# Causal multi-head attention followed by a gated feed-forward, with layer norms

A Trainium2 kernel in Tile, and a series of changes to it. Each change is traced through the code, then its result is given.

The attention part walks blocks of 512 queries, computes scores on TensorE after a separate pass for row maxima, takes the exponential on ScalarE, and gets the softmax sums from a ones column beside the values. Projection, layer norm and residual run as background generators that `Background` advances between score units or feed-forward chunks, and each block's result is stored in a DRAM tile `x1[j]`. The feed-forward then runs block by block, in one of two branches chosen by `flag`: split single-pass products if the weights survive rounding, plain fp32 otherwise. Tiles come from pools with a fixed number of slots per tag, and a tile's slot is released only after all its accessors. `manual_schedule(engines=ALL_ENGINES)` keeps each engine's instructions in the order in which the code writes them.

## The inputs

The reference program's inputs, by name, type and shape:

~~~text
L0_attn_x: float32 [1, 4096, 256]
L0_attn_w_attn: float32 [256, 768]
L0_attn_b_attn: float32 [768]
L0_attn_w_proj: float32 [256, 256]
L0_attn_b_proj: float32 [256]
L0_ffn_w1_w: float32 [1024, 256]
L0_ffn_w1_s: float32 [1024]
L0_ffn_w2_w: float32 [1024, 256]
L0_ffn_w2_s: float32 [1024]
L0_ffn_h1_w: float32 [1024, 1024]
L0_ffn_h1_s: float32 [1024]
L0_ffn_h2_w: float32 [1024, 1024]
L0_ffn_h2_s: float32 [1024]
L0_ffn_w3_w: float32 [256, 1024]
L0_ffn_w3_s: float32 [256]
~~~

## The kernel

This version passes the check below.

~~~python
from collections import deque
from contextlib import ExitStack
from itertools import chain, cycle
import concourse.bass as bass
import concourse.tile as tile
from concourse import mybir
from concourse._compat import with_exitstack
from concourse.masks import make_identity
F32 = mybir.dt.float32
F32R = mybir.dt.float32r
AF = mybir.ActivationFunctionType
ALU = mybir.AluOpType
AX = mybir.AxisListType
PSUM = bass.MemoryType.PSUM
P = 128
QB = 512
NT = QB // P
NEG = -1.0e30
EPS = 1e-5
LAG = 2
LEAD = 3
class Background:
    BESIDE = "beside"
    def __init__(self, beside=lambda: None):
        self.work = deque()
        self.beside = beside
    def piece(self, gen):
        done = next(gen, False)
        while done == self.BESIDE:
            self.beside()
            done = next(gen, False)
        return done
    def add(self, name, gen, size, first=False):
        self.work.insert(0 if first else len(self.work), [name, gen, size])
    def step(self):
        while self.work:
            head = self.work[0]
            head[2] = max(head[2] - 1, 0)
            if self.piece(head[1]) is not False:
                return
            self.work.popleft()
    def pace(self, left):
        for _ in range(-(-sum(size for *_, size in self.work) // left)):
            self.step()
    def finish(self, name=None):
        while self.work and (name is None or any(w[0] == name for w in self.work)):
            self.step()
@with_exitstack
def sandwich_kernel(
    ctx: ExitStack,
    tc: tile.TileContext,
    x: bass.AP,
    w_attn: bass.AP,
    b_attn: bass.AP,
    w_proj: bass.AP,
    b_proj: bass.AP,
    w1: bass.AP,
    w1_s: bass.AP,
    w2: bass.AP,
    w2_s: bass.AP,
    h1: bass.AP,
    h1_s: bass.AP,
    h2: bass.AP,
    h2_s: bass.AP,
    w3: bass.AP,
    w3_s: bass.AP,
    out: bass.AP,
):
    nc = tc.nc
    S, D = x.shape
    F = w1.shape[1]
    H = 16
    HD = D // H
    HW = 32
    VW = HD + 1
    G = H // 4
    NB = S // QB
    DC = D // P
    FC = F // P
    SCALE = HD ** -0.5
    const = ctx.enter_context(tc.tile_pool(name="const", bufs=1))
    xpool = ctx.enter_context(tc.tile_pool(name="xpool", bufs=3))
    scratch = ctx.enter_context(
        tc.tile_pool(name="scratch", bufs=1, space=bass.MemoryType.DRAM)
    )
    stat = ctx.enter_context(tc.tile_pool(name="stat", bufs=3))
    def rows(src, j):
        return src[j * QB : (j + 1) * QB, :].rearrange("(t p) d -> p t d", p=P)
    def load_block(j, src=x):
        t = xpool.tile([P, NT, D], F32, tag="x", name=f"x{j}")
        nc.sync.dma_start(out=t, in_=rows(src, j))
        return t
    x1 = [
        scratch.tile([QB, D], F32, tag=f"x1_{j}", name=f"x1_{j}") for j in range(NB)
    ]
    xb = {j: load_block(j) for j in range(2)}
    flag = ctx.enter_context(tc.tile_pool(name="flag", bufs=1)).tile(
        [1, 1], mybir.dt.int32, tag="flag", name="flag"
    )
    sources = {"w1": w1, "w2": w2, "h1": h1, "h2": h2, "w3": w3}
    rounded = {
        key: scratch.tile(list(src.shape), F32, tag=f"r_{key}", name=f"r_{key}")
        for key, src in sources.items()
    }
    ident = const.tile([P, P], F32, tag="ident", name="ident")
    make_identity(nc, ident)
    neghalf = const.tile([P, NT], F32, tag="neghalf", name="neghalf")
    nc.gpsimd.memset(neghalf, -0.5)
    def layernorm_stats(src, mv, t):
        st = stat.tile([P, nc.vector.BN_STATS_DIM], F32, tag="bn", name="bn")
        nc.vector.bn_stats(st, src)
        nc.vector.bn_aggr(mv[:, t, :], st)
    def mean_of(src, mv, t):
        junk = const.tile([P, D], F32, tag="junk", name="junk")
        nc.scalar.activation(
            junk, src, AF.Identity, scale=-1.0 / D, accum_out=mv[:, t, 0:1]
        )
    def spread_of(src, mv, t):
        junk = const.tile([P, D], F32, tag="junk", name="junk")
        nc.scalar.activation(
            junk, src, AF.Square, bias=mv[:, t, 0:1], accum_out=mv[:, t, 1:2]
        )
    def rstd_of(mv):
        ve = stat.tile([P, NT], F32, tag="ve", name="ve")
        nc.gpsimd.tensor_scalar(ve, mv[:, :, 1], 1.0 / D, EPS, ALU.mult, ALU.add)
        rstd = stat.tile([P, NT], F32, tag="rstd", name="rstd")
        nc.gpsimd.tensor_tensor(rstd, ve, neghalf, ALU.pow)
        return rstd
    def shift_and_scale(dst, src, mv, rstd, t, engine):
        engine.tensor_scalar(
            dst, src, mv[:, t, 0:1], rstd[:, t : t + 1], ALU.add, ALU.mult
        )
    def layernorm_rstd(mv):
        n = mv.shape[1]
        ve = stat.tile([P, n], F32, tag=f"ve{n}", name="ve")
        nc.vector.tensor_scalar_add(ve, mv[:, :, 1], EPS)
        rstd = stat.tile([P, n], F32, tag=f"rstd{n}", name="rstd")
        nc.gpsimd.tensor_tensor(rstd, ve, neghalf[:, 0:n], ALU.pow)
        return rstd
    def normalize(dst, src, mv, rstd, t, engine=nc.vector):
        engine.tensor_scalar(
            dst, src, mv[:, t, 0:1], rstd[:, t : t + 1], ALU.subtract, ALU.mult
        )
    pieces = ctx.enter_context(tc.tile_pool(name="pieces", bufs=1))
    def piece(tag, name, dtype=F32):
        return pieces.tile([P, QB], dtype, tag=tag, name=name)
    def weight_pieces(key, tags):
        return {
            (c, o): piece(tag, f"{key}_{c}_{o}", F32R) for (c, o), tag in tags.items()
        }
    spare = [f"{t}{i}" for t in ("wqk", "full", "hi", "lo") for i in range(2)]
    TAGS = {key: {(c, o): spare.pop(0) for c in range(DC) for o in range(2)} for key in ("w1", "w2")}
    for key, at in (("h1", 0), ("h2", FC)):
        TAGS[key] = {(c, o): f"k{at + c}_{o}" for o in range(2) for c in range(FC)}
    def load_pieces(src, tiles):
        for (c, o), t in tiles.items():
            nc.sync.dma_start(
                out=t.bitcast(F32), in_=src[c * P : (c + 1) * P, o * QB : (o + 1) * QB]
            )
    wp = const.tile([P, DC, D], F32, tag="wp", name="wp")
    bp = const.tile([P, D], F32, tag="bp", name="bp")
    weighed = [scratch.tile([G, P, QB], F32, tag=f"av_{j}", name=f"avd_{j}") for j in range(NB)]
    inverse = [scratch.tile([H, QB], F32, tag=f"inv_{j}", name=f"invd_{j}") for j in range(NB)]
    PREP, PROJECT, NORM = 26, 28, 12
    def project(j, room):
        last = j == NB - 1
        xj = load_block(j)
        sums = stat.tile([P, H * QB // P], F32, tag="sums", name=f"sums_{j}")
        heads = weighed[j].rearrange("g (h e) n -> (g h) e n", e=HW)
        nc.sync.dma_start(out=sums, in_=heads[:, HD, :].rearrange("h (a n) -> h a n", a=8))
        for _ in range(5 if 1 < j < NB - 1 else 3):
            yield True
        nc.vector.reciprocal(sums, sums)
        yield True
        nc.sync.dma_start(out=inverse[j].rearrange("h (a n) -> (h a) n", a=8), in_=sums)
        oT, inv = room.features(j)
        for c in range(DC):
            mine = slice(8 * c, 8 * (c + 1))
            nc.sync.dma_start(out=oT[:, c, :], in_=heads[mine, 0:HD, :])
            nc.sync.dma_start(
                out=inv[:, c, :],
                in_=inverse[j][mine, None, :].to_broadcast([8, HD, QB]),
            )
        for _ in range(4):
            yield True
        for c in range(DC):
            nc.gpsimd.tensor_tensor(oT[:, c, :], oT[:, c, :], inv[:, c, :], ALU.mult)
            yield True
        for _ in range(2):
            yield True
        y = room.tokens(j)
        mv = stat.tile([P, NT, 2], F32, tag="mv", name=f"mvy_{j}")
        for half in range(0, NT, 2):
            ps = room.bank(f"py_{j}_{half}").rearrange("p (t f) -> p t f", t=2)
            for t in range(2):
                for c in range(DC):
                    nc.tensor.matmul(
                        ps[:, t, :],
                        lhsT=oT[:, c, (half + t) * P : (half + t + 1) * P],
                        rhs=wp[:, c, :],
                        start=(c == 0),
                        stop=(c == DC - 1),
                    )
                yield Background.BESIDE
            if last:
                nc.vector.tensor_tensor(
                    y[:, half : half + 2, :],
                    ps,
                    bp[:, None, :].to_broadcast([P, 2, D]),
                    ALU.add,
                )
                for t in range(half, half + 2):
                    layernorm_stats(y[:, t, :], mv, t)
            else:
                nc.scalar.copy(y[:, half : half + 2, :], ps)
                nc.gpsimd.tensor_tensor(
                    y[:, half : half + 2, :],
                    y[:, half : half + 2, :],
                    bp[:, None, :].to_broadcast([P, 2, D]),
                    ALU.add,
                )
            yield True
        if not last:
            for t in range(NT):
                mean_of(y[:, t, :], mv, t)
                yield True
                spread_of(y[:, t, :], mv, t)
                yield True
        rstd = (layernorm_rstd if last else rstd_of)(mv)
        for t in range(NT):
            (normalize if last else shift_and_scale)(
                y[:, t, :], y[:, t, :], mv, rstd, t, nc.gpsimd
            )
            nc.gpsimd.tensor_tensor(y[:, t, :], y[:, t, :], xj[:, t, :], ALU.add)
            yield True
        nc.sync.dma_start(out=rows(x1[j], 0), in_=y)
        yield True
    def norm_block(j, room, done):
        xj = xb[j] = load_block(0, x1[j])
        for _ in range(3):
            yield True
        mv = stat.tile([P, NT, 2], F32, tag="mv", name=f"mvf_{j}")
        for t in range(NT):
            layernorm_stats(xj[:, t, :], mv, t)
            yield True
        rstd = layernorm_rstd(mv)
        xh = room.tokens(j)
        for t in range(NT):
            normalize(xh[:, t, :], xj[:, t, :], mv, rstd, t)
        yield True
        pts = [room.bank(f"ptf_{j}_{c}") for c in range(DC)]
        for c in range(DC):
            for t in range(NT):
                nc.tensor.transpose(
                    pts[c][:, t * P : (t + 1) * P], xh[:, t, c * P : (c + 1) * P], ident
                )
        done(pts)
        yield True
    ALL_ENGINES = {
        mybir.EngineType.PE,
        mybir.EngineType.Pool,
        mybir.EngineType.DVE,
        mybir.EngineType.Activation,
        mybir.EngineType.SP,
    }
    def load_scale(pool, src, tag):
        s = pool.tile([P, FC], F32, tag=tag, name=tag)
        nc.gpsimd.dma_start(out=s, in_=src.rearrange("(c p) -> p c", p=P))
        return s
    s1 = load_scale(const, w1_s, "s1")
    s2 = load_scale(const, w2_s, "s2")
    sh1 = load_scale(const, h1_s, "sh1")
    sh2 = load_scale(const, h2_s, "sh2")
    xT0 = [
        const.tile([P, DC, QB], F32R, tag=f"xT0{p}", name=f"xT0{p}") for p in "hl"
    ]
    with ExitStack() as actx:
        aw = actx.enter_context(tc.tile_pool(name="aw", bufs=1))
        kv = actx.enter_context(tc.tile_pool(name="kv", bufs=1))
        wk2 = actx.enter_context(tc.tile_pool(name="wk2", bufs=2))
        wk1 = actx.enter_context(tc.tile_pool(name="wk1", bufs=1))
        qp = actx.enter_context(tc.tile_pool(name="qp", bufs=3))
        ep = actx.enter_context(tc.tile_pool(name="ep", bufs=5))
        ps_s = actx.enter_context(tc.tile_pool(name="ps_s", bufs=2, space=PSUM))
        ps_av = actx.enter_context(tc.tile_pool(name="ps_av", bufs=1, space=PSUM))
        ps_m = actx.enter_context(tc.tile_pool(name="ps_m", bufs=3, space=PSUM))
        def bank(name):
            return ps_m.tile([P, 512], F32, tag="m", name=name)
        def two_banks(name):
            return ps_s.tile([P, 2, QB], F32, tag="s", name=name)
        class Room:
            def bank(self, name):
                return two_banks(name)[:, 0, :]
            def features(self, j):
                return [wk1.tile([P, DC, QB], F32, tag=t, name=f"{t}o_{j}") for t in ("o", "T")]
            def tokens(self, j):
                return wk1.tile([P, NT, D], F32, tag="y", name=f"y_{j}")
        wqk = [piece(f"wqk{d}", f"wqk{d}") for d in range(DC)]
        for d in range(DC):
            nc.scalar.dma_start(out=wqk[d], in_=w_attn[d * P : (d + 1) * P, 0 : 2 * D])
        wv = aw.tile([P, DC, D], F32, tag="wv", name="wv")
        nc.scalar.dma_start(
            out=wv, in_=w_attn[:, 2 * D : 3 * D].rearrange("(c p) f -> p c f", p=P)
        )
        bv = aw.tile([P, DC], F32, tag="bv", name="bv")
        nc.scalar.dma_start(out=bv, in_=b_attn[2 * D : 3 * D].rearrange("(c p) -> p c", p=P))
        bqk = aw.tile([P, 2 * DC], F32, tag="bqk", name="bqk")
        nc.scalar.dma_start(out=bqk, in_=b_attn[0 : 2 * D].rearrange("(s p) -> p s", p=P))
        nc.vector.tensor_scalar(bqk[:, 0:DC], bqk[:, 0:DC], SCALE, None, ALU.mult)
        two = aw.tile([P, 2], F32, tag="two", name="two")
        nc.vector.tensor_reduce(
            two,
            ident.rearrange("p (i pr e) -> p pr i e", i=2, pr=2)[:, :, :, 0:2],
            AX.XY,
            ALU.add,
        )
        identr = aw.tile([P, P], F32R, tag="identr", name="identr")
        nc.vector.tensor_copy(identr, ident)
        ones = [aw.tile([P, P], F32R, tag=f"ones{pr}", name=f"ones{pr}") for pr in range(2)]
        for pr in range(2):
            nc.vector.tensor_copy(ones[pr], two[:, pr : pr + 1].to_broadcast([P, P]))
        nc.scalar.dma_start(out=wp, in_=w_proj.rearrange("(c p) f -> p c f", p=P))
        nc.scalar.dma_start(out=bp, in_=b_proj.partition_broadcast(P))
        mask = aw.tile([P, QB], F32, tag="mask", name="mask")
        nc.gpsimd.memset(mask, 0.0)
        nc.gpsimd.affine_select(
            out=mask[:, QB - P : QB],
            in_=mask[:, QB - P : QB],
            compare_op=ALU.is_ge,
            fill=NEG,
            base=0,
            pattern=[[-1, P]],
            channel_multiplier=1,
        )
        vb, qT, mT = [], {}, {}
        halves_of = {
            (s, j): scratch.tile([H, 2, 2, HD, QB], F32, tag=f"{s}_{j}", name=f"{s}_{j}")
            for s in "kq"
            for j in range(NB)
        }
        def features(j, s, c, engine):
            i = "qk".index(s)
            ps = two_banks(f"p{s}_{j}_{c}")[:, 0, :]
            for d in range(DC):
                nc.tensor.matmul(
                    ps,
                    lhsT=wqk[d][:, i * D + c * P : i * D + (c + 1) * P],
                    rhs=xTs[j][:, d, :],
                    start=(d == 0),
                    stop=(d == DC - 1),
                )
                yield Background.BESIDE
            full = piece(f"full{c % 2}", f"full{s}_{j}_{c}")
            nc.scalar.activation(
                full,
                ps,
                AF.Identity,
                bias=bqk[:, i * DC + c : i * DC + c + 1],
                scale=1.0 if i else SCALE,
            )
            hi = piece(f"hi{c % 2}", f"hi{s}_{j}_{c}")
            engine.tensor_copy(hi.bitcast(F32R), full)
            lo = piece(f"lo{c % 2}", f"lo{s}_{j}_{c}")
            engine.tensor_tensor(lo.bitcast(F32R), full, hi.bitcast(F32R), ALU.subtract)
            for half, part in enumerate((hi, lo)):
                for d in range(2):
                    at = (d, half) if i else (half, d)
                    nc.sync.dma_start(
                        out=halves_of[s, j][8 * c : 8 * (c + 1), at[0], at[1]], in_=part
                    )
        def load_rows(tag, name, key, j, h):
            t = (piece if key == "k" else query)(tag, name, F32R)
            nc.sync.dma_start(
                out=t.bitcast(F32),
                in_=halves_of[key, j][h : h + 2].rearrange("h a b d n -> (h a b d) n"),
            )
            return t
        def query(tag, name, dtype):
            return qp.tile([P, QB], dtype, tag=tag, name=name)
        def queries(j, g):
            qT[j, g] = [
                load_rows(f"q{pr}", f"q{pr}_{j}_{g}", "q", j, 4 * g + 2 * pr) for pr in range(2)
            ]
        chunks = [(n, c) for n in range(G * NB) for c in range(n // G + 1)]
        RING = 2 * NB
        kT, asked = {}, [0]
        def keys(n, c):
            for pr in range(2):
                kT[n, c, pr] = load_rows(
                    f"k{asked[0] % RING}_{pr}", f"k{n}_{c}_{pr}", "k", c, 4 * (n % G) + 2 * pr
                )
            asked[0] += 1
        def ask(n, kt):
            while asked[0] < len(chunks) and chunks[asked[0]][0] <= n + 2:
                if asked[0] >= RING and chunks[asked[0] - RING] >= (n, (kt - 1) // NT):
                    return
                if n >= 2 * G and kt % 2:
                    return
                keys(*chunks[asked[0]])
                if n >= 2 * G:
                    return
        xTs = {}
        def prep(j, engine=nc.gpsimd):
            xj = xb[j] if j in xb else load_block(j)
            for _ in range(3):
                yield True
            mv = stat.tile([P, NT, 2], F32, tag="mv", name=f"mv_{j}")
            ahead = j < 2
            for t in range(NT):
                if ahead:
                    layernorm_stats(xj[:, t, :], mv, t)
                else:
                    mean_of(xj[:, t, :], mv, t)
                    yield True
                    spread_of(xj[:, t, :], mv, t)
                yield True
            v_j = kv.tile([P, NT, H * VW + HD], F32, tag=f"v{j}", name=f"v{j}")
            vb.append(v_j)
            nc.gpsimd.memset(v_j[:, :, H * VW :], 0.0)
            v_heads = v_j[:, :, 0 : H * VW].rearrange("p t (h e) -> p t h e", e=VW)
            nc.gpsimd.memset(v_heads[:, :, :, HD:VW], 1.0)
            rstd = (layernorm_rstd if ahead else rstd_of)(mv)
            for t in range(NT):
                (normalize if ahead else shift_and_scale)(
                    xj[:, t, :], xj[:, t, :], mv, rstd, t, engine
                )
                yield True
            for _ in range(3):
                yield True
            xT = xTs[j] = wk1.tile([P, DC, QB], F32, tag="T", name=f"xT_{j}")
            ps = two_banks(f"pt_{j}")
            for c in range(DC):
                for t in range(NT):
                    nc.tensor.transpose(
                        ps[:, c, t * P : (t + 1) * P], xj[:, t, c * P : (c + 1) * P], ident
                    )
            nc.scalar.copy(xT, ps)
            yield True
            for s in "kq":
                for c in range(DC):
                    yield from features(j, s, c, engine)
                    yield True
            for half in range(0, NT, 2):
                ps = two_banks(f"pv_{j}_{half}")[:, 0, :].rearrange("p (t f) -> p t f", t=2)
                for t in range(2):
                    for c in range(DC):
                        nc.tensor.matmul(
                            ps[:, t, :],
                            lhsT=xT[:, c, (half + t) * P : (half + t + 1) * P],
                            rhs=wv[:, c, :],
                            start=(c == 0),
                            stop=(c == DC - 1),
                        )
                    yield Background.BESIDE
                nc.scalar.copy(
                    v_heads[:, half : half + 2, :, 0:HD],
                    ps.rearrange("p t (h d) -> p t h d", d=HD),
                )
                yield True
        def maxima(j, g):
            mcol = mcols[g % 2]
            neg = stat.tile([P, NT, 4], F32, tag="neg", name=f"neg_{j}_{g}")
            for t in range(NT):
                mx = stat.tile([P, 4, NB], F32, tag="mx", name=f"mx_{j}_{g}_{t}")
                for c in range(j + 1):
                    n = QB if c < j else (t + 1) * P
                    yield [(j, g, t, c, pr, n, mx, neg, mcol) for pr in (1, 0)]
        class MaxUnit:
            def __init__(self, j, g, t, c, pr, n, mx, neg, mcol):
                self.at = j, g, t, c, pr
                self.n, self.mx, self.neg, self.mcol = n, mx, neg, mcol
                self.ps = {h: bank(f"pm_{j}_{g}_{t}_{c}_{h}") for h in (2 * pr, 2 * pr + 1)}
                self.diagonal = c == j
            def products(self):
                j, g, t, c, pr = self.at
                n = self.n
                for i, ps in enumerate(self.ps.values()):
                    r = slice(i * P // 2, (i + 1) * P // 2)
                    nc.tensor.matmul(
                        ps[:, 0:n],
                        lhsT=qT[j, g][pr][r, t * P : (t + 1) * P],
                        rhs=kT[G * j + g, c, pr][r, 0:n],
                        start=True,
                        stop=True,
                    )
            def finish(self):
                j, g, t, c, pr = self.at
                n = self.n
                for h, ps in self.ps.items():
                    if not self.diagonal:
                        nc.vector.tensor_reduce(
                            self.mx[:, h, c : c + 1], ps[:, 0:n], AX.X, ALU.max
                        )
                        continue
                    nc.vector.tensor_tensor_reduce(
                        out=ps[:, 0:n],
                        in0=ps[:, 0:n],
                        in1=mask[:, QB - n : QB],
                        scale=1.0,
                        scalar=-3.0e38,
                        op0=ALU.add,
                        op1=ALU.max,
                        accum_out=self.mx[:, h, c : c + 1],
                    )
                if not (self.diagonal and pr == 0):
                    return False
                neg, mcol = self.neg, self.mcol
                nc.vector.tensor_reduce(
                    neg[:, t, :], self.mx[:, :, 0 : j + 1], AX.X, ALU.max, negate=True
                )
                if t < NT - 1:
                    return False
                high = stat.tile([P, NT, 4], F32R, tag="high", name=f"high_{j}_{g}")
                nc.vector.tensor_copy(high, neg)
                col = mcol.rearrange("p t (i pr e) -> p t pr i e", i=2, pr=2)
                by_pair = [a.rearrange("p t (pr i) -> p t pr i", pr=2) for a in (neg, high)]
                nc.vector.tensor_copy(col[:, :, :, :, 0], by_pair[1])
                nc.vector.tensor_tensor(col[:, :, :, :, 1], *by_pair, ALU.subtract)
                return True
            def to_rows(self):
                j, g = self.at[:2]
                ps = two_banks(f"pmt_{j}_{g}")[:, 0, :]
                for t in range(NT):
                    nc.tensor.matmul(
                        ps[:, t * P : (t + 1) * P],
                        lhsT=self.mcol[:, t, :],
                        rhs=identr,
                        start=True,
                        stop=True,
                    )
                mrow = wk2.tile([P, QB], F32R, tag="mrow", name=f"mrow_{j}_{g}")
                nc.vector.tensor_copy(mrow, ps)
                mT[j, g] = mrow
        class ScoreUnit:
            def __init__(self, j, g, kt, pr, alone=False):
                self.at = j, g, kt, pr
                c, tt = divmod(kt, NT)
                self.k = kT[G * j + g, c, pr][:, tt * P : (tt + 1) * P]
                self.diagonal = c == j
                self.q0 = tt * P if self.diagonal else 0
                name = f"s_{j}_{g}_{kt}_{pr}"
                if alone:
                    self.ps = [bank(f"{name}_{i}") for i in range(2)]
                else:
                    both = ps_s.tile([P, 2, QB], F32, tag="s", name=name)
                    self.ps = [both[:, i, :] for i in range(2)]
                self.sources = [p[:, None, :] for p in self.ps] if alone else [both]
            def products(self):
                j, g, kt, pr = self.at
                for m in range(2):
                    for i in range(2):
                        r = slice(i * P // 2, (i + 1) * P // 2)
                        nc.tensor.matmul(
                            self.ps[i][:, self.q0 :],
                            lhsT=(self.k, ones[pr])[m][r, :],
                            rhs=(qT[j, g][pr], mT[j, g])[m][r, self.q0 :],
                            start=(m == 0),
                            stop=(m == 1),
                        )
            def finish(self):
                j, g, kt, pr = self.at
                q0 = self.q0
                e = ep.tile([P, 2, QB], F32, tag="e", name=f"e_{j}_{g}_{kt}_{pr}")
                at = 0
                for ps in self.sources:
                    n = ps.shape[1]
                    nc.scalar.activation(e[:, at : at + n, q0:], ps[:, :, q0:], AF.Exp)
                    at += n
                if self.diagonal:
                    at = e[:, :, q0 : q0 + P]
                    nc.gpsimd.affine_select(
                        out=at,
                        in_=at,
                        compare_op=ALU.is_ge,
                        fill=0.0,
                        base=0,
                        pattern=[[0, 2], [1, P]],
                        channel_multiplier=-1,
                    )
                return e
        class Values:
            def __init__(self):
                self.queue = deque()
                self.av = None
            def add(self, j, g, kt, q0, es, now):
                self.queue.append((now + LAG, j, g, kt, q0, es))
            def step(self, now):
                if not self.queue or self.queue[0][0] > now:
                    return
                _, j, g, kt, q0, es = self.queue.popleft()
                last = NT * (j + 1) - 1
                if self.av is None:
                    self.av = ps_av.tile([P, QB], F32, tag="av", name=f"av_{j}_{g}")
                for h in range(4):
                    o = (4 * g + h) * VW
                    nc.tensor.matmul(
                        self.av[h * HW : (h + 1) * HW, q0:],
                        lhsT=vb[kt // NT][:, kt % NT, o : o + HW],
                        rhs=es[h // 2][:, h % 2, q0:],
                        start=(kt == 0),
                        stop=(kt == last),
                    )
                if kt == last:
                    av_sb = wk1.tile([P, QB], F32, tag="av_sb", name=f"av_sb_{j}_{g}")
                    nc.scalar.copy(av_sb, self.av)
                    self.av = None
                    nc.sync.dma_start(out=weighed[j][g], in_=av_sb)
                    if g == G - 1 and j < NB - 1:
                        bg.add(("project", j), project(j, room), PROJECT)
        mcols = [aw.tile([P, NT, P], F32R, tag=f"mcol{i}", name=f"mcol{i}") for i in range(2)]
        for mcol in mcols:
            nc.gpsimd.memset(mcol.bitcast(F32), 0.0)
        PW = 256
        fit = aw.tile([P, PW], F32, tag="fit", name="fit")
        nc.gpsimd.memset(fit, 1.0)
        def halve_weights():
            places = [
                (key, (slice(c * P, (c + 1) * P), slice(o, o + PW)))
                for key, src in sources.items()
                for c in range(src.shape[0] // P)
                for o in range(0, src.shape[1], PW)
            ]
            loaded, done = deque(), deque()
            def load(key, at):
                w = wk2.tile([P, PW], F32, tag="wc", name="wc")
                nc.sync.dma_start(out=w, in_=sources[key][at])
                loaded.append(w)
            def store():
                key, at, hi = done.popleft()
                nc.sync.dma_start(out=rounded[key][at], in_=hi.bitcast(F32))
            load(*places[0])
            yield True
            for n, (key, at) in enumerate(places):
                if done:
                    store()
                if n + 1 < len(places):
                    load(*places[n + 1])
                w = loaded.popleft()
                hi = wk2.tile([P, PW], F32R, tag="wh", name="wh")
                nc.gpsimd.tensor_copy(hi, w)
                nc.gpsimd.tensor_tensor(w, w, hi, ALU.subtract)
                nc.gpsimd.tensor_scalar(w, w, 0.0, None, ALU.is_equal)
                nc.gpsimd.tensor_tensor(fit, fit, w, ALU.mult)
                done.append((key, at, hi))
                yield True
            store()
        def count_low():
            col = stat.tile([P, 1], F32, tag="col", name="col")
            nc.vector.tensor_reduce(col, fit, AX.X, ALU.add)
            ps = two_banks("pcol")[:, 0, :]
            nc.tensor.transpose(ps[0:1, 0:P], col, ident)
            total = stat.tile([1, 1], F32, tag="total", name="total")
            nc.vector.tensor_reduce(total, ps[0:1, 0:P], AX.X, ALU.add)
            nc.vector.tensor_scalar(flag, total, float(P * PW), None, ALU.is_lt)
        bg = Background(lambda: unit_beside())
        halving = halve_weights()
        actx.enter_context(tc.manual_schedule(engines=ALL_ENGINES))
        room = Room()
        def first_features(pts):
            for c in range(DC):
                hi, lo = (t[:, c, :] for t in xT0)
                nc.scalar.copy(hi, pts[c])
                nc.vector.tensor_tensor(lo, pts[c], hi, ALU.subtract)
        items = [(j, g) for j in range(NB) for g in range(G)]
        count = [NT * (j + 1) for j, g in items]
        first = [sum(count[:n]) for n in range(len(items) + 1)]
        stream = (pair for item in items for pair in maxima(*item))
        rows_due = deque()
        def issue(unit):
            unit.products()
            done = unit.finish()
            if done is True:
                rows_due.append((now + 4, unit))
            return done
        def rows_of(limit):
            while rows_due and rows_due[0][0] <= limit:
                rows_due.popleft()[1].to_rows()
        ahead, begun_pair, item = [], [], (0, 0)
        def unit_beside():
            j, g = item
            if not begun_pair and 1 <= j < NB - 1 and g < G - 1 and len(ahead) < NT:
                begun_pair.extend(next(stream))
                ahead.append(1)
            if begun_pair:
                issue(MaxUnit(*begun_pair.pop(0)))
        values = Values()
        W = {}
        alone = cycle((False, False, True))
        issued = now = 0
        ps = two_banks("pb")[:, 0, 0:D]
        for c in range(DC):
            nc.tensor.matmul(
                ps,
                lhsT=bv[:, c : c + 1].to_broadcast([P, P]),
                rhs=wp[:, c, :],
                start=(c == 0),
                stop=(c == DC - 1),
            )
        nc.vector.tensor_tensor(bp, bp, ps, ALU.add)
        for j in range(2):
            work = prep(j, (nc.vector, nc.gpsimd)[j])
            while bg.piece(work) is not False:
                pass
            if j == 0:
                for n in range(2):
                    queries(*items[n])
                    keys(*chunks[n])
        while issued < first[1] + LEAD:
            for args in next(stream):
                issue(MaxUnit(*args))
            issued += 1
        rows_of(now + 4)
        for n, (j, g) in enumerate(items):
            if n + 2 < len(items):
                queries(*items[n + 2])
            if g == G - 1 and j + 2 < NB:
                bg.finish(("prep", j + 2))
            if (j, g) == (NB - 2, 0):
                for key in ("w1", "w2"):
                    W[key] = weight_pieces(key, TAGS[key])
                    load_pieces(rounded[key], W[key])
            if (j, g) == (NB - 1, G - 2):
                for _ in halving:
                    pass
                bg.add(("norm", 0), norm_block(0, room, first_features), NORM)
            if (j, g) == (NB - 1, G - 1):
                W["h1"] = weight_pieces("h1", TAGS["h1"])
                load_pieces(rounded["h1"], W["h1"])
            item = j, g
            if g == G - 1:
                issued += len(ahead)
                ahead.clear()
            begun = issued
            goal = min(first[min(n + 2, len(items))] + LEAD, first[-1])
            for kt in range(count[n]):
                ask(n, kt)
                if (g, kt) == (0, 2) and j + 2 < NB:
                    bg.add(("prep", j + 2), prep(j + 2), PREP)
                due = begun + (goal - begun) * (kt + 1) // count[n] - issued
                pairs = [next(stream) for _ in range(due)]
                issued += due
                es = []
                if pairs:
                    issue(MaxUnit(*pairs[0][0]))
                es = [
                    issue(ScoreUnit(j, g, kt, pr, not pairs and next(alone)))
                    for pr in range(2)
                ]
                if pairs:
                    issue(MaxUnit(*pairs[0][1]))
                values.step(now + 1)
                for pair in pairs[1:]:
                    for args in pair:
                        issue(MaxUnit(*args))
                now += 2
                values.add(j, g, kt, max(kt - NT * j, 0) * P, es, now - 1)
                rows_of(now)
                bg.pace(count[n] - kt + count[n] * max(G - 2 - g, 0))
                if j > 0 and kt % 4 == 2 and kt < NT * j:
                    next(halving, None)
            rows_of(now + 2)
            if n == len(items) - 2:
                count_low()
        while values.queue:
            values.step(now)
            now += 1
        bg.finish()
    def feed_forward(halves):
        parts = 2 if halves else 1
        with ExitStack() as fctx:
            fw = fctx.enter_context(tc.tile_pool(name="fw", bufs=1))
            f1 = fctx.enter_context(tc.tile_pool(name="f1", bufs=1))
            f2 = fctx.enter_context(tc.tile_pool(name="f2", bufs=2))
            hp = fctx.enter_context(tc.tile_pool(name="hp", bufs=2 if halves else 3))
            ps_f = fctx.enter_context(tc.tile_pool(name="ps_f", bufs=6, space=PSUM))
            ps_t = fctx.enter_context(tc.tile_pool(name="ps_t", bufs=2, space=PSUM))
            fctx.enter_context(tc.manual_schedule(engines=ALL_ENGINES))
            def single(ap):
                return ap.bitcast(F32R) if halves else ap
            class Room:
                def bank(self, name):
                    return ps_t.tile([P, QB], F32, tag="t", name=f"{name}_{parts}")
                def features(self, j):
                    return [
                        t for i in range(parts, 3) for t in activations(DC, f"oi{i}_{parts}")
                    ]
                def tokens(self, j):
                    return f1.tile([P, NT, D], F32, tag="y", name=f"yn_{j}_{parts}")
            s3 = fw.tile([P, D], F32, tag="s3", name=f"s3_{parts}")
            nc.gpsimd.dma_start(out=s3, in_=w3_s.partition_broadcast(P))
            w3_r = fw.tile([P, FC, D], F32R, tag="w3", name=f"w3_{parts}")
            w3_sb = w3_r.bitcast(F32)
            room, bg = Room(), Background()
            if halves:
                tiles = {**W, "h2": weight_pieces("h2", TAGS["h2"])}
                load_pieces(rounded["h2"], tiles["h2"])
            nc.sync.dma_start(
                out=w3_sb, in_=(rounded if halves else sources)["w3"].rearrange("(c p) f -> p c f", p=P)
            )
            def weights(key, oc, kc):
                if halves:
                    at = slice(oc % 4 * P, (oc % 4 + 1) * P)
                    return [tiles[key][c, oc // 4][:, at] for c in range(kc)]
                w = f2.tile([P, FC, P], F32, tag="raw", name=f"{key}_{oc}")
                src = sources[key][:, oc * P : (oc + 1) * P]
                nc.sync.dma_start(out=w[:, 0:kc, :], in_=src.rearrange("(c p) f -> p c f", p=P))
                return [w[:, c, :] for c in range(kc)]
            def activations(n, name):
                return [
                    (f1 if halves and n == DC else hp).tile(
                        [P, n, QB], F32, tag=f"h{n}{p}", name=f"{name}{p}"
                    )
                    for p in "hl"[:parts]
                ]
            def settle(dst, c, full):
                if halves:
                    hi, lo = (single(d[:, c, :]) for d in dst)
                    nc.vector.tensor_copy(hi, full)
                    nc.vector.tensor_tensor(lo, full, hi, ALU.subtract)
            def chunk(dst, c, name):
                if not halves:
                    return dst[0][:, c, :]
                return f2.tile([P, QB], F32, tag="full", name=name)
            xTs = {}
            def keep_features(j):
                def done(pts):
                    xT = xTs[j] = activations(DC, f"xTf{parts}_{j}")
                    for c in range(DC):
                        nc.scalar.copy(single(xT[0][:, c, :]), pts[c])
                        if halves:
                            nc.vector.tensor_tensor(
                                single(xT[1][:, c, :]),
                                pts[c],
                                single(xT[0][:, c, :]),
                                ALU.subtract,
                            )
                return done
            def linear(key, ocs, src, kc, name, late=0):
                banks = [ps_f.tile([P, QB], F32, tag="f", name=f"{name}_{oc}") for oc in ocs]
                ws = [weights(key, oc, kc) for oc in ocs]
                for cs in filter(len, (range(kc - late), range(kc - late, kc))):
                    for ps, w in zip(banks, ws):
                        for c in cs:
                            for i, part in enumerate(src):
                                nc.tensor.matmul(
                                    ps,
                                    lhsT=w[c],
                                    rhs=single(part[:, c, :]),
                                    start=(c == 0 and i == 0),
                                    stop=(c == kc - 1 and i == parts - 1),
                                )
                        if cs.stop == kc:
                            yield ps
            xTs[0] = [t.bitcast(F32) for t in xT0]
            if not halves:
                xTs[0] = activations(DC, "xTf0")
                nc.vector.tensor_tensor(xTs[0][0], *xT0, ALU.add)
            due = []
            def leave(j, y, mv, ts, rstd):
                for i, t in enumerate(range(ts.start, ts.stop)):
                    nc.vector.tensor_scalar(
                        y[:, t, :], y[:, t, :], mv[:, t, 0:1], rstd[:, i : i + 1],
                        ALU.subtract, ALU.mult,
                    )
                    (nc.vector if (j, t) == (NB - 1, NT - 1) else nc.gpsimd).tensor_tensor(
                        y[:, t, :], y[:, t, :], xb[j][:, t, :], ALU.add
                    )
                nc.sync.dma_start(
                    out=out[j * QB + ts.start * P : j * QB + ts.stop * P, :].rearrange(
                        "(t p) d -> p t d", p=P
                    ),
                    in_=y[:, ts, :],
                )
            for j in range(NB):
                xT = xTs[j]
                ha = activations(FC, f"ha{parts}_{j}")
                if j == 1:
                    bg.add("project", project(NB - 1, room), PROJECT)
                for oc in range(FC):
                    za, = linear("w1", [oc], xT, DC, f"za{parts}_{j}")
                    zb, = linear("w2", [oc], xT, DC, f"zb{parts}_{j}")
                    sl = f2.tile([P, QB], F32, tag="sl", name=f"sl{parts}_{j}_{oc}")
                    nc.scalar.activation(sl, za, AF.Silu, scale=s1[:, oc : oc + 1])
                    h = chunk(ha, oc, f"fa{parts}_{j}_{oc}")
                    nc.vector.scalar_tensor_tensor(
                        h, zb, s2[:, oc : oc + 1], sl, ALU.mult, ALU.mult
                    )
                    settle(ha, oc, h)
                    bg.step()
                if j + 1 < NB:
                    bg.add("norm", norm_block(j + 1, room, keep_features(j + 1)), NORM)
                src = ha
                for layer, (key, sc) in enumerate((("h1", sh1), ("h2", sh2))):
                    hb = activations(FC, f"hb{parts}_{j}_{layer}")
                    ahead = 3 if halves and layer == 0 else 1
                    name = f"z{parts}_{j}_{layer}"
                    for oc, z in enumerate(
                        chain(
                            linear(key, range(ahead), src, FC, name, 3 if ahead > 1 else 0),
                            *(linear(key, [oc], src, FC, name) for oc in range(ahead, FC)),
                        )
                    ):
                        h = chunk(hb, oc, f"fb{parts}_{j}_{layer}_{oc}")
                        nc.scalar.activation(h, z, AF.Gelu, scale=sc[:, oc : oc + 1])
                        settle(hb, oc, h)
                        for _ in range(1 + 2 * (j == 1)):
                            bg.step()
                    src = hb
                bg.finish()
                y = f1.tile([P, NT, D], F32, tag="yf", name=f"yf{parts}_{j}")
                mv = stat.tile([P, NT, 2], F32, tag="mv", name=f"mvo{parts}_{j}")
                def outputs(ts, late=0):
                    banks = {t: ps_f.tile([P, QB], F32, tag="f", name=f"pyf{parts}_{j}_{t}") for t in ts}
                    for cs in filter(len, (range(FC - late), range(FC - late, FC))):
                        for t, ps in banks.items():
                            for c in cs:
                                for i, part in enumerate(src):
                                    nc.tensor.matmul(
                                        ps[:, 0:D],
                                        lhsT=single(part[:, c, t * P : (t + 1) * P]),
                                        rhs=(w3_r if halves else w3_sb)[:, c, :],
                                        start=(c == 0 and i == 0),
                                        stop=(c == FC - 1 and i == parts - 1),
                                    )
                            if cs.stop == FC:
                                yield t, ps
                for t, ps in chain(outputs(range(2), 2), *(outputs([t]) for t in range(2, NT))):
                    nc.vector.tensor_tensor(y[:, t, :], ps[:, 0:D], s3, ALU.mult)
                    layernorm_stats(y[:, t, :], mv, t)
                    if j == NB - 1:
                        one = slice(t, t + 1)
                        due.append((j, y, mv, one, layernorm_rstd(mv[:, one, :])))
                        while len(due) > (t < NT - 1):
                            leave(*due.pop(0))
                if j < NB - 1:
                    leave(j, y, mv, slice(0, NT), layernorm_rstd(mv))
    low = nc.values_load(flag, min_val=0, max_val=1)
    with tc.If(low < 1) as either:
        feed_forward(True)
    with either.Else():
        feed_forward(False)
def kernel(**inputs):
    import numpy as np
    import concourse.bacc as bacc
    from concourse.bass_utils import run_bass_kernel_spmd
    def given(name):
        return np.asarray(inputs["L0_" + name])
    x = given("attn_x")
    arrays = {
        "x": x.reshape(x.shape[-2:]),
        "w_attn": given("attn_w_attn"),
        "b_attn": given("attn_b_attn"),
        "w_proj": given("attn_w_proj"),
        "b_proj": given("attn_b_proj"),
    }
    for n in ("w1", "w2", "h1", "h2", "w3"):
        arrays[n + "_t"] = given(f"ffn_{n}_w").T
        arrays[n + "_s"] = given(f"ffn_{n}_s")
    arrays = {f"in_{k}_dram": np.ascontiguousarray(v) for k, v in arrays.items()}
    nc = bacc.Bacc("TRN2", target_bir_lowering=False, num_devices=1)
    args = [
        nc.dram_tensor(k, v.shape, mybir.dt.from_np(v.dtype), kind="ExternalInput").ap()
        for k, v in arrays.items()
    ]
    args.append(nc.dram_tensor("out_0_dram", x.shape[-2:], F32, kind="ExternalOutput").ap())
    with tile.TileContext(nc) as tc:
        sandwich_kernel(tc, *args)
    r = run_bass_kernel_spmd(nc, [arrays], core_ids=[0])
    return r.results[0]["out_0_dram"].reshape(x.shape)
~~~

## The check

Each version is built for the chip and then run in the instruction-level simulator with its race detector on. The run must end, and the outputs must be finite and agree with the reference within bounds. A version can fail by a data race (a PSUM bank conflict among them), a semaphore race, a deadlock, NaN or inf, wrong values, a read of memory that it has not written, or a refusal by the build. The simulator fills memory that was never written with NaN and refuses most reads of bytes that still belong to an earlier tile. Tile gives a tile its slot at its first write; tiles of one tag take their slots in the order in which the code first writes them, while other ready work may be reordered; a deadlock over slots is found when the kernel is built.

## Change 1, to the kernel above

~~~diff
--- before.py
+++ after.py
@@ -235,10 +235,14 @@
             yield True
         nc.sync.dma_start(out=rows(x1[j], 0), in_=y)
         yield True
-    def norm_block(j, room, done):
-        xj = xb[j] = load_block(0, x1[j])
-        for _ in range(3):
-            yield True
+    def norm_block(j, room, done, early=None):
+        if early is None:
+            xb[j] = load_block(0, x1[j])
+            for _ in range(3):
+                yield True
+        else:
+            xb[j] = early
+        xj = xb[j]
         mv = stat.tile([P, NT, 2], F32, tag="mv", name=f"mvf_{j}")
         for t in range(NT):
             layernorm_stats(xj[:, t, :], mv, t)
@@ -248,6 +252,8 @@
         for t in range(NT):
             normalize(xh[:, t, :], xj[:, t, :], mv, rstd, t)
         yield True
+        if early is not None:
+            yield True
         pts = [room.bank(f"ptf_{j}_{c}") for c in range(DC)]
         for c in range(DC):
             for t in range(NT):
@@ -874,6 +880,8 @@
             for j in range(NB):
                 xT = xTs[j]
                 ha = activations(FC, f"ha{parts}_{j}")
+                if j + 1 < NB:
+                    early = load_block(0, x1[j + 1])
                 if j == 1:
                     bg.add("project", project(NB - 1, room), PROJECT)
                 for oc in range(FC):
@@ -888,7 +896,8 @@
                     settle(ha, oc, h)
                     bg.step()
                 if j + 1 < NB:
-                    bg.add("norm", norm_block(j + 1, room, keep_features(j + 1)), NORM)
+                    norm = norm_block(j + 1, room, keep_features(j + 1), early)
+                    bg.add("norm", norm, NORM)
                 src = ha
                 for layer, (key, sc) in enumerate((("h1", sh1), ("h2", sh2))):
                     hb = activations(FC, f"hb{parts}_{j}_{layer}")
@@ -903,7 +912,7 @@
                         h = chunk(hb, oc, f"fb{parts}_{j}_{layer}_{oc}")
                         nc.scalar.activation(h, z, AF.Gelu, scale=sc[:, oc : oc + 1])
                         settle(hb, oc, h)
-                        for _ in range(1 + 2 * (j == 1)):
+                        for _ in range(1 + (j == 1)):
                             bg.step()
                     src = hb
                 bg.finish()
~~~

The feed-forward loop now loads the next block's `x1` rows through `load_block` at the start of each block, hands the tile to `norm_block` as `early`, and takes fewer background steps per chunk in block 1. Two things are to be checked: whether each `x1[j + 1]` is stored before its early load, and whether every `xpool` tile's slot comes free without waiting on work behind it, across both branches.

For blocks below `NB - 1`, `project` stores `x1` in the attention part, which ends with `bg.finish()`. `project(NB - 1, room)` is drained by block 1's `bg.finish()`, and its rows are loaded in block `NB - 2`. With more than three blocks, as the guard `1 < j < NB - 1` presumes, every early load follows its store.

`xpool` has three slots. The tile behind `xb[0]` is read by `leave` in both branches, so its release waits for the Else branch. In block 1 of `feed_forward(True)`, `x1[1]` holds a second slot until that block's `leave`, and the new load of `x1[2]` takes the third. After `oc = 0`, `bg.step()` starts `project`, whose `load_block(j)` finds no slot.

SP stops there, with the `sums` load written behind it. VectorE, a strict FIFO by the Trainium skill's "PSUM — Partial Sum Buffer", stops at `nc.vector.reciprocal(sums, sums)`, issued after `oc = 3`. Chunks 4 and 5 keep both `sl` slots, ScalarE stops at chunk 6, and all six `ps_f` banks fill. Block 1's `y` never forms, so `leave` never frees `x1[1]`, the slot SP awaits.

Verdict: it deadlocks.

Result: the version deadlocked.

~~~text
DeadlockException: Deadlock detected!
Tile x7_22008 (needed by I-22009, InstDMACopy from kernel.py::91) is waiting for a slot of tag 'x' of pool 'xpool' (bufs=3); all of that tag's slots are held by x0_19678, x0_21381, x0_21990.
Tile sl2_1_6_22110 (needed by I-22111, InstActivation from kernel.py::891) is waiting for a slot of tag 'sl' of pool 'f2' (bufs=2); all of that tag's slots are held by sl2_1_4_22071, sl2_1_5_22094.
Tile z2_1_0_0_22134 (needed by I-22137, InstMatmult from kernel.py::851) is waiting for a slot of tag 'f' of pool 'ps_f' (bufs=6); all of that tag's slots are held by za2_1_6_22100, za2_1_7_22116, zb2_1_4_22066, zb2_1_5_22089, zb2_1_6_22105, zb2_1_7_22121.
If the tiles on a line above must be live at the same time, raise bufs= for their tag or give some of them another tag.
[cut]
~~~

## Change 2, to the kernel above

~~~diff
--- before.py
+++ after.py
@@ -235,10 +235,14 @@
             yield True
         nc.sync.dma_start(out=rows(x1[j], 0), in_=y)
         yield True
-    def norm_block(j, room, done):
-        xj = xb[j] = load_block(0, x1[j])
-        for _ in range(3):
-            yield True
+    def norm_block(j, room, done, early=None):
+        if early is None:
+            xb[j] = load_block(0, x1[j])
+            for _ in range(3):
+                yield True
+        else:
+            xb[j] = early
+        xj = xb[j]
         mv = stat.tile([P, NT, 2], F32, tag="mv", name=f"mvf_{j}")
         for t in range(NT):
             layernorm_stats(xj[:, t, :], mv, t)
@@ -248,6 +252,8 @@
         for t in range(NT):
             normalize(xh[:, t, :], xj[:, t, :], mv, rstd, t)
         yield True
+        if early is not None:
+            yield True
         pts = [room.bank(f"ptf_{j}_{c}") for c in range(DC)]
         for c in range(DC):
             for t in range(NT):
@@ -771,6 +777,7 @@
             fw = fctx.enter_context(tc.tile_pool(name="fw", bufs=1))
             f1 = fctx.enter_context(tc.tile_pool(name="f1", bufs=1))
             f2 = fctx.enter_context(tc.tile_pool(name="f2", bufs=2))
+            xf = fctx.enter_context(tc.tile_pool(name="xf", bufs=2))
             hp = fctx.enter_context(tc.tile_pool(name="hp", bufs=2 if halves else 3))
             ps_f = fctx.enter_context(tc.tile_pool(name="ps_f", bufs=6, space=PSUM))
             ps_t = fctx.enter_context(tc.tile_pool(name="ps_t", bufs=2, space=PSUM))
@@ -874,6 +881,9 @@
             for j in range(NB):
                 xT = xTs[j]
                 ha = activations(FC, f"ha{parts}_{j}")
+                if j + 1 < NB:
+                    early = xf.tile([P, NT, D], F32, tag="x", name=f"x{parts}_{j + 1}")
+                    nc.sync.dma_start(out=early, in_=rows(x1[j + 1], 0))
                 if j == 1:
                     bg.add("project", project(NB - 1, room), PROJECT)
                 for oc in range(FC):
@@ -888,7 +898,8 @@
                     settle(ha, oc, h)
                     bg.step()
                 if j + 1 < NB:
-                    bg.add("norm", norm_block(j + 1, room, keep_features(j + 1)), NORM)
+                    norm = norm_block(j + 1, room, keep_features(j + 1), early)
+                    bg.add("norm", norm, NORM)
                 src = ha
                 for layer, (key, sc) in enumerate((("h1", sh1), ("h2", sh2))):
                     hb = activations(FC, f"hb{parts}_{j}_{layer}")
@@ -903,7 +914,7 @@
                         h = chunk(hb, oc, f"fb{parts}_{j}_{layer}_{oc}")
                         nc.scalar.activation(h, z, AF.Gelu, scale=sc[:, oc : oc + 1])
                         settle(hb, oc, h)
-                        for _ in range(1 + 2 * (j == 1)):
+                        for _ in range(1 + (j == 1)):
                             bg.step()
                     src = hb
                 bg.finish()
~~~

The feed-forward loop loads the next block's `x1` rows at the start of each block into a new two-buffer pool `xf`, passes the tile to `norm_block` as `early`, and takes fewer background steps in block 1. Two things are to be checked: whether two `xf` buffers cover each tile's life from load to `leave`, and whether `x1[NB - 1]` is fully stored before its early load.

In block j, `xf` holds `xb[j]` (from j = 1 on) and the tile for block j + 1. The next load, in block j + 1, needs the slot last read by `leave` of block j, which is written before it. Two buffers cover these lives. `project(NB - 1, room)` is drained by block 1's `bg.finish()`, while `x1[NB - 1]` is loaded in block `NB - 2`, so with more than three blocks its store comes first.

Space is the third place. `wqk[d]` is 512 wide and takes `2 * D` columns, so D is 256; `h1` spans two column pieces, so F is 1024. Per partition, `pieces` has 40 tags of 2 KiB, 80 KiB. `xpool` takes 12, and `xT0`, `wp`, `bp` and `junk` in `const` take 12. `feed_forward(True)` adds `fw` 9, `f1` 16, `f2` 8, `xf` 8, and `hp` two buffers of two 16 KiB tags, 64.

That is 209 KiB, and over 211 with `stat` and the small constants. The Trainium skill's "SBUF — State Buffer" gives about 208 usable. `hp`, the last SBUF pool opened, does not fit.

Verdict: the build refuses it.

Result: the version was refused by the build.

~~~text
ValueError: Not enough space for pool "hp" with 64 kb per partition, max_allocated=0 in MemoryType.SB. There was 59.71875 kb per partition left
  Pool allocated at kernel.py:781
  line 978, in kernel: sandwich_kernel(tc, *args)
~~~

## Change 3, to the kernel above

~~~diff
--- before.py
+++ after.py
@@ -164,7 +164,8 @@
     PREP, PROJECT, NORM = 26, 28, 12
     def project(j, room):
         last = j == NB - 1
-        xj = load_block(j)
+        xj = room.block(j)
+        nc.sync.dma_start(out=xj, in_=rows(x, j))
         sums = stat.tile([P, H * QB // P], F32, tag="sums", name=f"sums_{j}")
         heads = weighed[j].rearrange("g (h e) n -> (g h) e n", e=HW)
         nc.sync.dma_start(out=sums, in_=heads[:, HD, :].rearrange("h (a n) -> h a n", a=8))
@@ -235,10 +236,14 @@
             yield True
         nc.sync.dma_start(out=rows(x1[j], 0), in_=y)
         yield True
-    def norm_block(j, room, done):
-        xj = xb[j] = load_block(0, x1[j])
-        for _ in range(3):
-            yield True
+    def norm_block(j, room, done, early=None):
+        if early is None:
+            xb[j] = load_block(0, x1[j])
+            for _ in range(3):
+                yield True
+        else:
+            xb[j] = early
+        xj = xb[j]
         mv = stat.tile([P, NT, 2], F32, tag="mv", name=f"mvf_{j}")
         for t in range(NT):
             layernorm_stats(xj[:, t, :], mv, t)
@@ -248,6 +253,8 @@
         for t in range(NT):
             normalize(xh[:, t, :], xj[:, t, :], mv, rstd, t)
         yield True
+        if early is not None:
+            yield True
         pts = [room.bank(f"ptf_{j}_{c}") for c in range(DC)]
         for c in range(DC):
             for t in range(NT):
@@ -291,6 +298,8 @@
         class Room:
             def bank(self, name):
                 return two_banks(name)[:, 0, :]
+            def block(self, j):
+                return xpool.tile([P, NT, D], F32, tag="x", name=f"x{j}")
             def features(self, j):
                 return [wk1.tile([P, DC, QB], F32, tag=t, name=f"{t}o_{j}") for t in ("o", "T")]
             def tokens(self, j):
@@ -780,6 +789,8 @@
             class Room:
                 def bank(self, name):
                     return ps_t.tile([P, QB], F32, tag="t", name=f"{name}_{parts}")
+                def block(self, j):
+                    return f1.tile([P, NT, D], F32, tag="yf", name=f"x{j}_{parts}")
                 def features(self, j):
                     return [
                         t for i in range(parts, 3) for t in activations(DC, f"oi{i}_{parts}")
@@ -874,6 +885,8 @@
             for j in range(NB):
                 xT = xTs[j]
                 ha = activations(FC, f"ha{parts}_{j}")
+                if j + 1 < NB:
+                    early = load_block(0, x1[j + 1])
                 if j == 1:
                     bg.add("project", project(NB - 1, room), PROJECT)
                 for oc in range(FC):
@@ -888,7 +901,8 @@
                     settle(ha, oc, h)
                     bg.step()
                 if j + 1 < NB:
-                    bg.add("norm", norm_block(j + 1, room, keep_features(j + 1)), NORM)
+                    norm = norm_block(j + 1, room, keep_features(j + 1), early)
+                    bg.add("norm", norm, NORM)
                 src = ha
                 for layer, (key, sc) in enumerate((("h1", sh1), ("h2", sh2))):
                     hb = activations(FC, f"hb{parts}_{j}_{layer}")
@@ -903,7 +917,7 @@
                         h = chunk(hb, oc, f"fb{parts}_{j}_{layer}_{oc}")
                         nc.scalar.activation(h, z, AF.Gelu, scale=sc[:, oc : oc + 1])
                         settle(hb, oc, h)
-                        for _ in range(1 + 2 * (j == 1)):
+                        for _ in range(1 + (j == 1)):
                             bg.step()
                     src = hb
                 bg.finish()
~~~

The next block's `x1` rows are loaded at the start of each feed-forward block, and `project` takes its input tile from `room.block`, which in the feed-forward is `f1`'s single `yf` slot. Two things are to be checked: whether `project`'s tile and the `y` tiles hold `yf` in turn without a circular wait, and whether `xpool` always has a slot for `early`.

Block 0's `y` enters `yf` after that block's `bg.finish()` and is last read by the output DMA in `leave`. `project` first writes its `yf` tile in the step after `oc = 0` of block 1, behind all of that `leave`. Its last read is the GpSimd add of `xj[:, t, :]`, issued no later than block 1's `bg.finish()`. Only then does block 1's `y` get its first write, the multiply by `s3`. Each holder waits on work written before it, so no circle forms. In the attention part `room.block` is an `xpool` tile filled from `rows(x, j)`.

`xpool` has three slots. `xb[0]` is read by `leave` in both branches and keeps one through `feed_forward(True)`. Block 0 adds `x1[1]`; block 1 adds `x1[2]`, making three, and `project` asks for none. Block 2's `early` takes the slot of `x1[1]`, whose last reader is block 1's `leave`, already written; later blocks repeat this. The Else branch opens with `xb[0]` and two free slots. `norm_block`, given `early`, loads nothing. The store of `x1[NB - 1]` is drained by block 1's `bg.finish()`, and with more than three blocks the early load of those rows, in block `NB - 2`, comes after it.

Verdict: it passes the check.

Result: the version passed the check.
